# A change to a kernel

A Trainium2 kernel in raw Bass. Each change is traced through the code before it is run; then its result is given, and at the end why.

## The inputs

The reference program's inputs, by name, type and shape:

~~~text
x: float32 [8, 512, 1024]
ctx_2048: float32 [8, 512, 1024]
L0_xattn_theta_w: float32 [256, 512]
L0_xattn_theta_b: float32 [256]
L0_xattn_phi_w: float32 [256, 512]
L0_xattn_phi_b: float32 [256]
L0_xattn_g_w: float32 [256, 512]
L0_xattn_g_b: float32 [256]
L0_xattn_w_w: float32 [512, 256]
L0_xattn_w_b: float32 [512]
L0_xattn_bn_gamma: float32 [512]
L0_xattn_bn_beta: float32 [512]
L0_xattn_bn_mean: float32 [512]
L0_xattn_bn_var: float32 [512]
~~~

## The kernel

This version passes the check below.

~~~python
from contextlib import ExitStack
import concourse.bass as bass
from concourse import mybir
P = 128
BANKS = 8
BANK = 512
def xattn(nc, x, ctx_in, theta_wT, phi_wT, g_w, w_wT, columns, rows, out):
    f32 = mybir.dt.float32
    f32r = mybir.dt.float32r
    ALU = mybir.AluOpType
    ACT = mybir.ActivationFunctionType
    B, C, N = x.shape
    CI = theta_wT.shape[1]
    CB, IB, NB = C // P, CI // P, N // P
    NH = N // BANK
    Q = 32
    QUARTERS = P // Q
    NQ = N // QUARTERS
    EPS = 1e-5
    SLOTS = 4
    OUTS = CB * NH
    BW = P + 2
    RING = 3
    V_BANK = BANKS - CB
    WARM_UP = 8
    THETA_B, PHI_B, G_B = 0, IB, 2 * IB
    W_B, MEAN, BETA, GAMMA, VAR = (3 * IB + n * CB for n in range(5))
    COLS = columns.shape[1]
    TASKS = (["S0", "S1", "S2", "S3", "theta0", "mirror0", "mirror1", "theta1"]
             + ["T0", "T1", "T2", "T3", "L0", "L1", "theta2", "theta3"] + [f"out{n}" for n in range(OUTS)])
    PER_BATCH = len(TASKS)
    def done(b, task):
        return PER_BATCH * b + BANKS + TASKS.index(task) + 1
    def half_of(n):
        return n // (2 * NH) * 2 + n % 2, n // 2 % NH
    def reusable(b, task):
        return done(b, task) - BANKS
    S_BLOCKS = [slice(0, 3), slice(1, 4), slice(2, 4), slice(0, 4, 3)]
    WHOLE = [(slice(1, 3), slice(1, 3)), (slice(2, 4), slice(1, 3)), (slice(3, 4), slice(1, 2)), (slice(0, 1), slice(0, 1))]
    MIRRORS = [[(0, 1), (0, 2), (1, 2)], [(1, 3), (2, 3), (3, 0)]]
    with ExitStack() as ctx:
        def sb(name, shape, dt=f32):
            return ctx.enter_context(nc.sbuf_tensor(name, shape, dt))
        def sem(name):
            return ctx.enter_context(nc.semaphore(name))
        Z = sb("Z", [P, C // Q, NQ])
        X = sb("X", [P, CB, N])
        XH, XL = sb("XH", [P, CB, N], f32r), sb("XL", [P, CB, N], f32r)
        ZTH, ZTL = sb("ZTH", [P, NB, CB, BW], f32r), sb("ZTL", [P, NB, CB, BW], f32r)
        ring = sb("ring", [P, RING, C])
        full = sb("full", [P, CB, CB, P])
        SH, SL = sb("SH", [P, CB, CB, P], f32r), sb("SL", [P, CB, CB, P], f32r)
        thH, thL = sb("thH", [P, IB, N], f32r), sb("thL", [P, IB, N], f32r)
        TH, TL = sb("TH", [P, CB, CI], f32r), sb("TL", [P, CB, CI], f32r)
        LH, LL = sb("LH", [P, IB, C], f32r), sb("LL", [P, IB, C], f32r)
        stage = sb("stage", [P, SLOTS, BANK])
        phiT = sb("phiT", [P, CB, CI])
        phiTH, phiTL = sb("phiTH", [P, CB, CI], f32r), sb("phiTL", [P, CB, CI], f32r)
        thetaTH, thetaTL = sb("thetaTH", [P, CB, CI], f32r), sb("thetaTL", [P, CB, CI], f32r)
        VH, VL = sb("VH", [P, CB, C], f32r), sb("VL", [P, CB, C], f32r)
        cols = sb("cols", [P, COLS])
        phi_b_row = sb("phi_b_row", [P, CI])
        h_row = sb("h_row", [P, C])
        ident = sb("ident", [P, P])
        ones = sb("ones", [P, P])
        zsum = sb("zsum", [P, CB])
        phi_sum_parts = sb("phi_sum_parts", [P, CI])
        phi_sum = sb("phi_sum", [P, IB])
        shift = sb("shift", [P, CB])
        scale = sb("scale", [P, CB])
        newton = sb("newton", [P, 3, CB])
        full_rows = full[:, :, :, :].rearrange("p a b c -> p a (b c)")
        T_full = full_rows[:, 0:2, :].rearrange("p a (b i) -> p (a b) i", i=CI)
        L_full = full_rows[:, 2:4, :]
        gw_raw, wwT_raw = stage[:, 0:IB, :], stage[:, IB:2 * IB, :]
        h_parts = full_rows[:, 0:IB, :]
        thetaT_raw = full_rows[:, 2:4, :].rearrange("p a (b i) -> p (a b) i", i=CI)
        bank = [ctx.enter_context(nc.psum_tensor(f"bank{i}", [P, BANK], f32)) for i in range(BANKS)]
        def bank_of(task):
            return bank[TASKS.index(task) % BANKS]
        params_loaded, thetaT_loaded, phiT_loaded = sem("params_loaded"), sem("thetaT_loaded"), sem("phiT_loaded")
        slot_moved = [sem(f"slot_moved{i}") for i in range(SLOTS)]
        z_loaded = [sem(f"z_loaded{a}") for a in range(QUARTERS)]
        x_loaded = [sem(f"x_loaded{j}") for j in range(CB)]
        ident_zeroed, ident_made, ones_made = sem("ident_zeroed"), sem("ident_made"), sem("ones_made")
        var_ready, rooted, chained = sem("var_ready"), sem("rooted"), sem("chained")
        scales_made, h_parts_step = sem("scales_made"), sem("h_parts_step")
        z_half_loaded = [sem(f"z_half_loaded{a}") for a in range(QUARTERS)]
        scaled = sem("scaled")
        v_rounded, w_rounded = sem("v_rounded"), sem("w_rounded")
        theta_w_split, phi_w_split = sem("theta_w_split"), sem("phi_w_split")
        filled, drained = sem("filled"), sem("drained")
        zt_made, zt_rounded, zt_split = sem("zt_made"), sem("zt_rounded"), sem("zt_split")
        x_rounded, x_split = sem("x_rounded"), sem("x_split")
        s_rounded, mirror_rounded, theta_rounded = sem("s_rounded"), sem("mirror_rounded"), sem("theta_rounded")
        parts_step, phi_summed = sem("parts_step"), sem("phi_summed")
        t_rounded, t_split, l_rounded, l_split = sem("t_rounded"), sem("t_split"), sem("l_rounded"), sem("l_split")
        PARTS = ((0, 0), (0, 1), (1, 0))
        ZT, XX, SS, THETA, TT, LX = (ZTH, ZTL), (XH, XL), (SH, SL), (thH, thL), (TH, TL), (LH, LL)
        THETA_W, PHI_W, VV = (thetaTH, thetaTL), (phiTH, phiTL), (VH, VL)
        def ring_blocks(n):
            return ring[:, n % RING, :].rearrange("p (a c) -> p a c", c=P)
        def s_row(t, i):
            return t[:, i, S_BLOCKS[i], :]
        def s_bank(i):
            n = len(range(CB)[S_BLOCKS[i]])
            return bank_of(f"S{i}")[:, 0:n * BW].rearrange("p (a c) -> p a c", c=BW)
        def mirrored(t, n):
            bk = bank_of(f"mirror{n}")[:, 0:3 * P].rearrange("p (a c) -> p a c", c=P)
            if n == 0:
                return (t[:, 1:3, 0, :], bk[:, 0:2, :]), (t[:, 2, 1, :], bk[:, 2, :])
            return (t[:, 3, 1:3, :], bk[:, 0:2, :]), (t[:, 0, 3, :], bk[:, 2, :])
        block = ctx.enter_context(nc.Block())
        @block.sync
        def _(sp):
            def load_z(b):
                for a in range(QUARTERS):
                    sp.dma_start(Z[a * Q:(a + 1) * Q, :, :],
                                 ctx_in[b, :, a * NQ:(a + 1) * NQ].rearrange("(g q) n -> q g n", q=Q)
                                 ).then_inc(z_loaded[a], 16)
            def load_x(b, j):
                sp.dma_start(X[:, j, :], x[b, j * P:(j + 1) * P, :]).then_inc(x_loaded[j], 16)
            def store(b, n):
                j, h = half_of(n)
                sp.dma_start(out[b, j * P:(j + 1) * P, h * BANK:(h + 1) * BANK],
                             stage[:, n % SLOTS, :]).then_inc(slot_moved[n % SLOTS], 16)
            def load_weights_of_v(m):
                sp.dma_start(gw_raw[:, m, :], g_w[m * P:(m + 1) * P, :]).then_inc(slot_moved[m], 16)
                sp.dma_start(wwT_raw[:, m, :], w_wT[m * P:(m + 1) * P, :]).then_inc(slot_moved[IB + m], 16)
            def load_first_z(half, loaded):
                for a in range(QUARTERS):
                    at = half * NQ // 2
                    sp.dma_start(Z[a * Q:(a + 1) * Q, :, at:at + NQ // 2],
                                 ctx_in[0, :, a * NQ + at:a * NQ + at + NQ // 2].rearrange("(g q) n -> q g n", q=Q)
                                 ).then_inc(loaded[a], 16)
            load_weights_of_v(0)
            sp.dma_start(cols[:, :], columns).then_inc(params_loaded, 16)
            load_first_z(0, z_half_loaded)
            load_weights_of_v(1)
            load_first_z(1, z_loaded)
            sp.dma_start(thetaT_raw, theta_wT.rearrange("(a p) i -> p a i", p=P)).then_inc(thetaT_loaded, 16)
            load_x(0, 0)
            load_x(0, 1)
            sp.dma_start(phiT[:, :, :], phi_wT.rearrange("(a p) i -> p a i", p=P)).then_inc(phiT_loaded, 16)
            sp.dma_start(phi_b_row[:, :], rows.to_broadcast([P, CI])).then_inc(phiT_loaded, 16)
            load_x(0, 2)
            load_x(0, 3)
            with sp.Fori(0, B - 1) as b:
                sp.wait_ge(zt_made, NB * b + NB)
                load_z(b + 1)
                for n in range(OUTS):
                    sp.wait_ge(drained, done(b, f"out{n}"))
                    store(b, n)
                    j, h = half_of(n)
                    if h == NH - 1:
                        load_x(b + 1, j)
            for n in range(OUTS):
                sp.wait_ge(drained, done(B - 1, f"out{n}"))
                store(B - 1, n)
            for i in range(SLOTS):
                sp.wait_ge(slot_moved[i], 16 * (1 + B * OUTS // SLOTS))
        @block.gpsimd
        def _(pool):
            nc.gpsimd.memset(ident[:, :], 0.0).then_inc(ident_zeroed, 1)
            nc.gpsimd.memset(ones[:, :], 1.0).then_inc(ones_made, 1)
            pool.wait_ge(ident_zeroed, 1)
            nc.gpsimd.affine_select(out=ident[:, :], in_=ident[:, :], compare_op=ALU.not_equal, fill=1.0, base=0,
                                    pattern=[[-1, P]], channel_multiplier=1).then_inc(ident_made, 1)
            pool.wait_ge(params_loaded, 16)
            for m in range(IB):
                pool.wait_ge(slot_moved[IB + m], 16)
                nc.gpsimd.tensor_scalar(h_parts[:, m, :], wwT_raw[:, m, :], cols[:, G_B + m:G_B + m + 1], None,
                                        ALU.mult).then_inc(h_parts_step, 1)
            pool.wait_ge(h_parts_step, IB)
            nc.gpsimd.tensor_tensor(h_parts[:, 0, :], h_parts[:, 0, :], h_parts[:, 1, :],
                                    ALU.add).then_inc(h_parts_step, 1)
            for n, (lowest, raw, high, split) in enumerate(((thetaTL, thetaT_raw, thetaTH, theta_w_split),
                                                            (phiTL, phiT, phiTH, phi_w_split))):
                pool.wait_ge(w_rounded, n + 1)
                nc.gpsimd.tensor_tensor(lowest[:, :, :], raw[:, :, :], high[:, :, :].bitcast(f32),
                                        ALU.subtract).then_inc(split, 1)
        @block.scalar
        def _(act):
            def round_zt(b, n):
                act.wait_ge(zt_made, NB * b + n + 1)
                nc.scalar.copy(ZTH[:, n, :, 0:P], ring_blocks(n)).then_inc(zt_rounded, 1)
            def round_x(b, j):
                act.wait_ge(x_loaded[j], 16 * b + 16)
                nc.scalar.copy(XH[:, j, :], X[:, j, :]).then_inc(x_rounded, 1)
            def round_s(b, i):
                act.wait_ge(filled, done(b, f"S{i}"))
                blocks, at = WHOLE[i]
                nc.scalar.copy(zsum[:, i:i + 1], s_bank(i)[:, 0, P:P + 1])
                nc.scalar.copy(full[:, i, blocks, :], s_bank(i)[:, at, 0:P])
                nc.scalar.copy(s_row(SH, i), s_bank(i)[:, :, 0:P]).then_inc(s_rounded, 1)
            def round_theta(b, n):
                m, h = n % IB, n // IB
                act.wait_ge(filled, done(b, f"theta{n}"))
                nc.scalar.activation(thH[:, m, h * BANK:(h + 1) * BANK], bank_of(f"theta{n}")[:, :],
                                     ACT.Identity, bias=cols[:, THETA_B + m:THETA_B + m + 1]).then_inc(theta_rounded, 1)
            def round_mirror(b, n):
                act.wait_ge(filled, done(b, f"mirror{n}"))
                for place, made in mirrored(SH, n):
                    last = nc.scalar.copy(place, made)
                last.then_inc(mirror_rounded, 1)
            def round_t(b, i):
                act.wait_ge(drained, done(b, f"T{i}"))
                nc.scalar.copy(TH[:, i, :], T_full[:, i, :]).then_inc(t_rounded, 1)
            def round_l(b, m):
                act.wait_ge(drained, done(b, f"L{m}"))
                nc.scalar.copy(LH[:, m, :], L_full[:, m, :]).then_inc(l_rounded, 1)
            def scale_out(b, n):
                j, _ = half_of(n)
                act.wait_ge(filled, done(b, f"out{n}"))
                act.wait_ge(slot_moved[n % SLOTS], 16 * (OUTS // SLOTS) * b + 16 * (n // SLOTS + 1))
                nc.scalar.activation(stage[:, n % SLOTS, :], bank_of(f"out{n}")[:, :], ACT.Identity,
                                     bias=shift[:, j:j + 1], scale=scale[:, j:j + 1]).then_inc(scaled, 1)
            def batch(b, last):
                def round_next_zt(n):
                    if not last:
                        round_zt(b + 1, n)
                round_s(b, 0)
                round_x(b, 0)
                round_x(b, 1)
                round_s(b, 1)
                round_x(b, 2)
                round_x(b, 3)
                round_s(b, 2)
                round_s(b, 3)
                round_next_zt(0)
                round_next_zt(1)
                round_theta(b, 0)
                round_mirror(b, 0)
                round_mirror(b, 1)
                round_theta(b, 1)
                for i in range(CB):
                    round_t(b, i)
                    if i < CB - 1:
                        round_next_zt(2 + i)
                round_next_zt(5)
                round_next_zt(6)
                round_next_zt(7)
                round_l(b, 0)
                round_l(b, 1)
                round_theta(b, 2)
                round_theta(b, 3)
                for n in range(OUTS):
                    scale_out(b, n)
            act.wait_ge(var_ready, 1)
            nc.scalar.activation(newton[:, 1, :], newton[:, 0, :], ACT.Sqrt).then_inc(rooted, 1)
            for n in range(NB):
                round_zt(0, n)
            act.wait_ge(filled, BANKS)
            nc.scalar.copy(h_row[:, :], bank[V_BANK - 1][:, :]).then_inc(drained, 1)
            act.wait_ge(thetaT_loaded, 16)
            nc.scalar.copy(thetaTH[:, :, :], thetaT_raw).then_inc(w_rounded, 1)
            act.wait_ge(phiT_loaded, 32)
            nc.scalar.copy(phiTH[:, :, :], phiT[:, :, :]).then_inc(w_rounded, 1)
            for i in range(CB):
                nc.scalar.copy(VH[:, i, :], bank[V_BANK + i][:, :]).then_inc(v_rounded, 1)
            act.wait_ge(theta_w_split, 1)
            act.wait_ge(scales_made, 1)
            with act.Fori(0, B - 1) as b:
                batch(b, False)
            batch(B - 1, True)
        @block.vector
        def _(dve):
            links = [0]
            def link(instruction):
                links[0] += 1
                instruction.then_inc(chained, 1)
                dve.wait_ge(chained, links[0])
            def low(dst, whole, high):
                return nc.vector.tensor_tensor(dst, whole, high.bitcast(f32), ALU.subtract)
            def make_zt(b, n, first=False):
                if not first:
                    dve.wait_ge(zt_split, NB * b + n - RING + 1)
                nc.vector.transpose(ring[:, n % RING, :].rearrange("p (g q) -> p g q", q=Q),
                                    Z[:, :, n * Q:(n + 1) * Q]).then_inc(zt_made, 1)
            def split_zt(b, n):
                dve.wait_ge(zt_rounded, NB * b + n + 1)
                low(ZTL[:, n, :, 0:P], ring_blocks(n), ZTH[:, n, :, 0:P]).then_inc(zt_split, 1)
            def split_x(b, j):
                dve.wait_ge(x_rounded, CB * b + j + 1)
                low(XL[:, j, :], X[:, j, :], XH[:, j, :]).then_inc(x_split, 1)
            def split_s(b, i):
                dve.wait_ge(s_rounded, CB * b + i + 1)
                low(s_row(SL, i), s_bank(i)[:, :, 0:P], s_row(SH, i)).then_inc(drained, 1)
            def sum_phi(b, j):
                if j == 0:
                    nc.vector.tensor_scalar(phi_sum_parts[:, :], phiT[:, 0, :], zsum[:, 0:1], None,
                                            ALU.mult).then_inc(parts_step, 1)
                    return
                dve.wait_ge(parts_step, CB * b + j)
                nc.vector.scalar_tensor_tensor(out=phi_sum_parts[:, :], in0=phiT[:, j, :], scalar=zsum[:, j:j + 1],
                                               in1=phi_sum_parts[:, :], op0=ALU.mult,
                                               op1=ALU.add).then_inc(parts_step, 1)
            def split_theta(b, n):
                m, h = n % IB, n // IB
                part = slice(h * BANK, (h + 1) * BANK)
                dve.wait_ge(theta_rounded, IB * NH * b + n + 1)
                nc.vector.scalar_tensor_tensor(out=thL[:, m, part], in0=bank_of(f"theta{n}")[:, :],
                                               scalar=cols[:, THETA_B + m:THETA_B + m + 1],
                                               in1=thH[:, m, part].bitcast(f32),
                                               op0=ALU.add, op1=ALU.subtract).then_inc(drained, 1)
            def split_mirror(b, n):
                dve.wait_ge(mirror_rounded, 2 * b + n + 1)
                for (place, made), (high, _) in zip(mirrored(SL, n), mirrored(SH, n)):
                    last = low(place, made, high)
                last.then_inc(drained, 1)
            def whole_t(b, i):
                dve.wait_ge(filled, done(b, f"T{i}"))
                if i == CB - 1:
                    nc.vector.scalar_tensor_tensor(out=phi_sum[:, :], in0=cols[:, PHI_B:PHI_B + IB], scalar=float(N),
                                                   in1=bank_of(f"T{i}")[:, CI:CI + IB],
                                                   op0=ALU.mult, op1=ALU.add).then_inc(phi_summed, 1)
                nc.vector.scalar_tensor_tensor(out=T_full[:, i, :], in0=phi_b_row[:, :], scalar=zsum[:, i:i + 1],
                                               in1=bank_of(f"T{i}")[:, 0:CI],
                                               op0=ALU.mult, op1=ALU.add).then_inc(drained, 1)
            def split_t(b, i):
                dve.wait_ge(t_rounded, CB * b + i + 1)
                low(TL[:, i, :], T_full[:, i, :], TH[:, i, :]).then_inc(t_split, 1)
            def whole_l(b, m):
                dve.wait_ge(filled, done(b, f"L{m}"))
                nc.vector.scalar_tensor_tensor(out=L_full[:, m, :], in0=h_row[:, :], scalar=phi_sum[:, m:m + 1],
                                               in1=bank_of(f"L{m}")[:, :],
                                               op0=ALU.mult, op1=ALU.add).then_inc(drained, 1)
            def split_l(b, m):
                dve.wait_ge(l_rounded, IB * b + m + 1)
                low(LL[:, m, :], L_full[:, m, :], LH[:, m, :]).then_inc(l_split, 1)
            def add_up(b, n):
                j, h = half_of(n)
                dve.wait_ge(scaled, OUTS * b + n + 1)
                nc.vector.tensor_tensor(stage[:, n % SLOTS, :], stage[:, n % SLOTS, :],
                                        X[:, j, h * BANK:(h + 1) * BANK], ALU.add).then_inc(drained, 1)
            def batch(b, last):
                def make_next_zt(n):
                    if last:
                        return
                    if n == 0:
                        for a in range(QUARTERS):
                            dve.wait_ge(z_loaded[a], 16 * b + 32)
                    make_zt(b + 1, n)
                def split_next_zt(n):
                    if not last:
                        split_zt(b + 1, n)
                split_s(b, 0)
                sum_phi(b, 0)
                split_x(b, 0)
                split_x(b, 1)
                split_s(b, 1)
                sum_phi(b, 1)
                split_x(b, 2)
                split_x(b, 3)
                split_s(b, 2)
                sum_phi(b, 2)
                split_s(b, 3)
                sum_phi(b, 3)
                make_next_zt(0)
                make_next_zt(1)
                split_theta(b, 0)
                split_mirror(b, 0)
                split_mirror(b, 1)
                split_next_zt(0)
                split_next_zt(1)
                split_theta(b, 1)
                whole_t(b, 0)
                make_next_zt(2)
                split_t(b, 0)
                whole_t(b, 1)
                make_next_zt(3)
                split_t(b, 1)
                whole_t(b, 2)
                split_next_zt(2)
                make_next_zt(4)
                split_t(b, 2)
                whole_t(b, 3)
                split_t(b, 3)
                for n in (5, 6, 7):
                    split_next_zt(n - 2)
                    make_next_zt(n)
                dve.wait_ge(phi_summed, b + 1)
                whole_l(b, 0)
                whole_l(b, 1)
                split_l(b, 0)
                split_l(b, 1)
                split_next_zt(6)
                split_next_zt(7)
                split_theta(b, 2)
                split_theta(b, 3)
                for n in range(OUTS):
                    add_up(b, n)
            dve.wait_ge(params_loaded, 16)
            v, root, r = (newton[:, n, :] for n in range(3))
            nc.vector.tensor_scalar(v, cols[:, VAR:VAR + CB], EPS, None, ALU.add).then_inc(var_ready, 1)
            for t, value in ((ZTH, 1.0), (ZTL, 0.0)):
                nc.vector.memset(t[:, :, :, P:BW].bitcast(f32), value)
            dve.wait_ge(rooted, 1)
            link(nc.vector.reciprocal(r, root))
            link(nc.vector.tensor_tensor(root, r, r, ALU.mult))
            link(nc.vector.tensor_tensor(root, root, v, ALU.mult))
            link(nc.vector.tensor_scalar(root, root, -0.5, 1.5, ALU.mult, ALU.add))
            link(nc.vector.tensor_tensor(r, r, root, ALU.mult))
            link(nc.vector.tensor_tensor(r, r, cols[:, GAMMA:GAMMA + CB], ALU.mult))
            link(nc.vector.tensor_tensor(shift[:, :], cols[:, W_B:W_B + CB], cols[:, MEAN:MEAN + CB], ALU.subtract))
            link(nc.vector.tensor_tensor(shift[:, :], shift[:, :], r, ALU.mult))
            link(nc.vector.tensor_tensor(shift[:, :], shift[:, :], cols[:, BETA:BETA + CB], ALU.add))
            nc.vector.tensor_scalar(scale[:, :], r, 1.0 / N, None, ALU.mult).then_inc(scales_made, 1)
            for n in range(NB + 1):
                if n < NB:
                    for a in range(QUARTERS):
                        if n == 0:
                            dve.wait_ge(z_half_loaded[a], 16)
                        if n == NB // 2:
                            dve.wait_ge(z_loaded[a], 16)
                    make_zt(0, n, first=n < RING)
                if n > 0:
                    split_zt(0, n - 1)
            for i in range(CB):
                if i == 0:
                    dve.wait_ge(drained, V_BANK)
                dve.wait_ge(v_rounded, i + 1)
                low(VL[:, i, :], bank[V_BANK + i][:, :], VH[:, i, :]).then_inc(drained, 1)
            with dve.Fori(0, B - 1) as b:
                batch(b, False)
            batch(B - 1, True)
        @block.tensor
        def _(pe):
            def product(dst, blocks):
                for n, (stationary, moving) in enumerate(blocks):
                    for q, (s, m) in enumerate(PARTS):
                        last = nc.tensor.matmul(dst, stationary(s), moving(m), start=(n == 0 and q == 0),
                                                stop=(n == len(blocks) - 1 and q == len(PARTS) - 1))
                return last
            def gram(b, i):
                pe.wait_ge(drained, reusable(b, f"S{i}"))
                for n in range(NB):
                    if i == 0:
                        pe.wait_ge(zt_split, NB * b + n + 1)
                    for q, (s, m) in enumerate(PARTS):
                        mm = nc.tensor.matmul(s_bank(i), ZT[s][:, n, i, 0:P], ZT[m][:, n, S_BLOCKS[i], :],
                                              start=(n == 0 and q == 0), stop=(n == NB - 1 and q == 2))
                mm.then_inc(filled, 1)
            def theta(b, n):
                m, h = n % IB, n // IB
                pe.wait_ge(drained, reusable(b, f"theta{n}"))
                product(bank_of(f"theta{n}")[:, :],
                        [(lambda s, j=j: THETA_W[s][:, j, m * P:(m + 1) * P],
                          lambda q, j=j: XX[q][:, j, h * BANK:(h + 1) * BANK]) for j in range(CB)]).then_inc(filled, 1)
            def mirror(b, n):
                pe.wait_ge(drained, reusable(b, f"mirror{n}"))
                pe.wait_ge(drained, done(b, f"S{MIRRORS[n][-1][0]}"))
                for q, (i, j) in enumerate(MIRRORS[n]):
                    mm = nc.tensor.transpose(bank_of(f"mirror{n}")[:, q * P:(q + 1) * P],
                                             full[:, i, j, :], ident[:, :])
                mm.then_inc(filled, 1)
            def batch(b):
                for i in range(CB):
                    gram(b, i)
                pe.wait_ge(theta_w_split, 1)
                pe.wait_ge(x_split, CB * b + CB)
                theta(b, 0)
                mirror(b, 0)
                mirror(b, 1)
                theta(b, 1)
                pe.wait_ge(phi_w_split, 1)
                for i in range(CB):
                    if i < 2:
                        pe.wait_ge(drained, done(b, f"mirror{i}"))
                    mm = product(bank_of(f"T{i}")[:, 0:CI],
                                 [(lambda s, j=j: SS[s][:, j, i, :],
                                   lambda q, j=j: PHI_W[q][:, j, :]) for j in range(CB)])
                    if i == CB - 1:
                        pe.wait_ge(parts_step, CB * b + CB)
                        for m in range(IB):
                            mm = nc.tensor.matmul(bank_of(f"T{i}")[:, CI + m:CI + m + 1],
                                                  phi_sum_parts[:, m * P:(m + 1) * P], ones[:, 0:1],
                                                  start=True, stop=True)
                    mm.then_inc(filled, 1)
                pe.wait_ge(drained, reusable(b, "L1"))
                for j in range(CB):
                    pe.wait_ge(t_split, CB * b + j + 1)
                    for m in range(IB):
                        for q, (s, v) in enumerate(PARTS):
                            mm = nc.tensor.matmul(bank_of(f"L{m}")[:, :], TT[s][:, j, m * P:(m + 1) * P],
                                                  VV[v][:, j, :], start=(j == 0 and q == 0), stop=(j == CB - 1 and q == 2))
                        if j == CB - 1:
                            mm.then_inc(filled, 1)
                theta(b, 2)
                theta(b, 3)
                for n in range(OUTS):
                    pe.wait_ge(drained, reusable(b, f"out{n}"))
                    if n == 0:
                        pe.wait_ge(l_split, IB * b + IB)
                    if n == 2:
                        pe.wait_ge(drained, done(b, "theta3"))
                    j, h = half_of(n)
                    product(bank_of(f"out{n}")[:, :],
                            [(lambda s, m=m: LX[s][:, m, j * P:(j + 1) * P],
                              lambda q, m=m: THETA[q][:, m, h * BANK:(h + 1) * BANK]) for m in range(IB)]).then_inc(filled, 1)
            pe.wait_ge(ones_made, 1)
            for n in range(WARM_UP):
                mm = nc.tensor.matmul(bank[0][:, 0:P], ones[:, :], ones[:, :], start=True, stop=True)
            mm.then_inc(drained, V_BANK - 1)
            for m in range(IB):
                pe.wait_ge(slot_moved[m], 16)
                pe.wait_ge(slot_moved[IB + m], 16)
                for i in range(CB):
                    mm = nc.tensor.matmul(bank[V_BANK + i][:, :], gw_raw[:, m, i * P:(i + 1) * P], wwT_raw[:, m, :],
                                          start=(m == 0), stop=(m == IB - 1))
                    if m == IB - 1:
                        mm.then_inc(filled, 1)
            pe.wait_ge(h_parts_step, IB + 1)
            nc.tensor.matmul(bank[V_BANK - 1][:, :], ones[:, :], h_parts[:, 0, :], start=True, stop=True
                             ).then_inc(filled, V_BANK)
            pe.wait_ge(ident_made, 1)
            with pe.Fori(0, B - 1) as b:
                batch(b)
            batch(B - 1)
def kernel(**inputs):
    import numpy as np
    import concourse.bacc as bacc
    from concourse.bass_utils import run_bass_kernel_spmd
    def of(name):
        return np.ascontiguousarray(inputs[name])
    def blocks(name):
        return of(f"L0_xattn_{name}").reshape(-1, P).T
    x = of("x")
    columns = np.concatenate([blocks(n) for n in
                              ("theta_b", "phi_b", "g_b", "w_b", "bn_mean", "bn_beta", "bn_gamma", "bn_var")], axis=1)
    rows = of("L0_xattn_phi_b")[None, :]
    arrays = {
        "x": x,
        "ctx": of("ctx_2048"),
        "theta_wT": np.ascontiguousarray(of("L0_xattn_theta_w").T),
        "phi_wT": np.ascontiguousarray(of("L0_xattn_phi_w").T),
        "g_w": of("L0_xattn_g_w"),
        "w_wT": np.ascontiguousarray(of("L0_xattn_w_w").T),
        "columns": np.ascontiguousarray(columns),
        "rows": np.ascontiguousarray(rows),
    }
    nc = bacc.Bacc("TRN2", target_bir_lowering=False, num_devices=1)
    args = [nc.dram_tensor(f"{name}_dram", a.shape, mybir.dt.from_np(a.dtype), kind="ExternalInput").ap()
            for name, a in arrays.items()]
    args.append(nc.dram_tensor("out_dram", x.shape, mybir.dt.from_np(x.dtype), kind="ExternalOutput").ap())
    xattn(nc, *args)
    r = run_bass_kernel_spmd(nc, [{f"{name}_dram": a for name, a in arrays.items()}], core_ids=[0])
    return r.results[0]["out_dram"]
~~~

## The check

Each version is built for the chip and then run in the instruction-level simulator with its race detector on. The run must end, and the outputs must be finite and agree with the reference within bounds. A version can fail by a data race, a semaphore race, a deadlock, NaN or inf, wrong values, a read of memory that it has not written, or a refusal by the build. The simulator fills memory that was never written with NaN and refuses most reads of bytes that still belong to an earlier tile.

## Change 1, to the kernel above

~~~diff
--- before.py
+++ after.py
@@ -19,6 +19,7 @@
     EPS = 1e-5
     SLOTS = 4
     OUTS = CB * NH
+    FOLD_STEPS = 2 * QUARTERS + 1
     BW = P + 2
     RING = 3
     V_BANK = BANKS - CB
@@ -65,13 +66,17 @@
         ones = sb("ones", [P, P])
         zsum = sb("zsum", [P, CB])
         phi_sum_parts = sb("phi_sum_parts", [P, CI])
+        quarter_sums = sb("quarter_sums", [P, CI // Q])
+        phi_b_folded = sb("phi_b_folded", [Q, CI // Q])
         phi_sum = sb("phi_sum", [P, IB])
         shift = sb("shift", [P, CB])
         scale = sb("scale", [P, CB])
-        newton = sb("newton", [P, 3, CB])
         full_rows = full[:, :, :, :].rearrange("p a b c -> p a (b c)")
         T_full = full_rows[:, 0:2, :].rearrange("p a (b i) -> p (a b) i", i=CI)
         L_full = full_rows[:, 2:4, :]
+        phi_sum_turned = full_rows[:, CB - 1, P:P + CI]
+        folded = phi_sum_parts[0:Q, 0:QUARTERS * CI // Q].rearrange("q (a g) -> q a g", a=QUARTERS)
+        newton = phi_sum_parts[:, 0:3 * CB].rearrange("p (n j) -> p n j", j=CB)
         gw_raw, wwT_raw = stage[:, 0:IB, :], stage[:, IB:2 * IB, :]
         h_parts = full_rows[:, 0:IB, :]
         thetaT_raw = full_rows[:, 2:4, :].rearrange("p a (b i) -> p (a b) i", i=CI)
@@ -93,7 +98,8 @@
         zt_made, zt_rounded, zt_split = sem("zt_made"), sem("zt_rounded"), sem("zt_split")
         x_rounded, x_split = sem("x_rounded"), sem("x_split")
         s_rounded, mirror_rounded, theta_rounded = sem("s_rounded"), sem("mirror_rounded"), sem("theta_rounded")
-        parts_step, phi_summed = sem("parts_step"), sem("phi_summed")
+        parts_step, turned, quarters_summed = sem("parts_step"), sem("turned"), sem("quarters_summed")
+        fold_step = sem("fold_step")
         t_rounded, t_split, l_rounded, l_split = sem("t_rounded"), sem("t_split"), sem("l_rounded"), sem("l_split")
         PARTS = ((0, 0), (0, 1), (1, 0))
         ZT, XX, SS, THETA, TT, LX = (ZTH, ZTL), (XH, XL), (SH, SL), (thH, thL), (TH, TL), (LH, LL)
@@ -179,6 +185,33 @@
                 pool.wait_ge(w_rounded, n + 1)
                 nc.gpsimd.tensor_tensor(lowest[:, :, :], raw[:, :, :], high[:, :, :].bitcast(f32),
                                         ALU.subtract).then_inc(split, 1)
+            by_block = phi_b_folded[:, :].rearrange("q (m s) -> q m s", s=QUARTERS)
+            pool.wait_ge(phi_w_split, 1)
+            for s in range(QUARTERS):
+                if s > 0:
+                    pool.wait_ge(fold_step, s)
+                nc.gpsimd.tensor_scalar(by_block[:, :, s], cols[s * Q:(s + 1) * Q, PHI_B:PHI_B + IB], float(N), None,
+                                        ALU.mult).then_inc(fold_step, 1)
+            def fold(b):
+                pool.wait_ge(quarters_summed, b + 1)
+                for a in range(QUARTERS):
+                    pool.wait_ge(fold_step, FOLD_STEPS * b + QUARTERS + a)
+                    if a == 0:
+                        nc.gpsimd.tensor_tensor(folded[:, a, :], quarter_sums[0:Q, :], phi_b_folded[:, :],
+                                                ALU.add).then_inc(fold_step, 1)
+                    else:
+                        nc.gpsimd.tensor_tensor(folded[:, a, :], quarter_sums[a * Q:(a + 1) * Q, :],
+                                                ones[a * Q:(a + 1) * Q, 0:CI // Q], ALU.mult).then_inc(fold_step, 1)
+                pool.wait_ge(fold_step, FOLD_STEPS * b + 2 * QUARTERS)
+                nc.gpsimd.tensor_tensor(folded[:, 0:2, :], folded[:, 0:2, :], folded[:, 2:4, :],
+                                        ALU.add).then_inc(fold_step, 1)
+                pair = folded[:, 0:2, :].rearrange("q a (m s) -> q a m s", s=QUARTERS)
+                for s in range(QUARTERS):
+                    pool.wait_ge(fold_step, FOLD_STEPS * b + 2 * QUARTERS + 1 + s)
+                    nc.gpsimd.tensor_tensor(phi_sum[s * Q:(s + 1) * Q, :], pair[:, 0, :, s], pair[:, 1, :, s],
+                                            ALU.add).then_inc(fold_step, 1)
+            with pool.Fori(0, B) as b:
+                fold(b)
         @block.scalar
         def _(act):
             def round_zt(b, n):
@@ -295,6 +328,13 @@
                 nc.vector.scalar_tensor_tensor(out=phi_sum_parts[:, :], in0=phiT[:, j, :], scalar=zsum[:, j:j + 1],
                                                in1=phi_sum_parts[:, :], op0=ALU.mult,
                                                op1=ALU.add).then_inc(parts_step, 1)
+            def turn_phi_sum(b):
+                dve.wait_ge(parts_step, CB * b + CB)
+                nc.vector.transpose(phi_sum_turned, phi_sum_parts[:, :]).then_inc(turned, 1)
+            def sum_quarters(b):
+                dve.wait_ge(turned, b + 1)
+                nc.vector.tensor_reduce(quarter_sums[:, :], phi_sum_turned.rearrange("p (g q) -> p g q", q=Q),
+                                        mybir.AxisListType.X, ALU.add).then_inc(quarters_summed, 1)
             def split_theta(b, n):
                 m, h = n % IB, n // IB
                 part = slice(h * BANK, (h + 1) * BANK)
@@ -310,10 +350,6 @@
                 last.then_inc(drained, 1)
             def whole_t(b, i):
                 dve.wait_ge(filled, done(b, f"T{i}"))
-                if i == CB - 1:
-                    nc.vector.scalar_tensor_tensor(out=phi_sum[:, :], in0=cols[:, PHI_B:PHI_B + IB], scalar=float(N),
-                                                   in1=bank_of(f"T{i}")[:, CI:CI + IB],
-                                                   op0=ALU.mult, op1=ALU.add).then_inc(phi_summed, 1)
                 nc.vector.scalar_tensor_tensor(out=T_full[:, i, :], in0=phi_b_row[:, :], scalar=zsum[:, i:i + 1],
                                                in1=bank_of(f"T{i}")[:, 0:CI],
                                                op0=ALU.mult, op1=ALU.add).then_inc(drained, 1)
@@ -357,7 +393,9 @@
                 split_s(b, 3)
                 sum_phi(b, 3)
                 make_next_zt(0)
+                turn_phi_sum(b)
                 make_next_zt(1)
+                sum_quarters(b)
                 split_theta(b, 0)
                 split_mirror(b, 0)
                 split_mirror(b, 1)
@@ -379,7 +417,7 @@
                 for n in (5, 6, 7):
                     split_next_zt(n - 2)
                     make_next_zt(n)
-                dve.wait_ge(phi_summed, b + 1)
+                dve.wait_ge(fold_step, FOLD_STEPS * b + QUARTERS + FOLD_STEPS)
                 whole_l(b, 0)
                 whole_l(b, 1)
                 split_l(b, 0)
@@ -470,12 +508,6 @@
                     mm = product(bank_of(f"T{i}")[:, 0:CI],
                                  [(lambda s, j=j: SS[s][:, j, i, :],
                                    lambda q, j=j: PHI_W[q][:, j, :]) for j in range(CB)])
-                    if i == CB - 1:
-                        pe.wait_ge(parts_step, CB * b + CB)
-                        for m in range(IB):
-                            mm = nc.tensor.matmul(bank_of(f"T{i}")[:, CI + m:CI + m + 1],
-                                                  phi_sum_parts[:, m * P:(m + 1) * P], ones[:, 0:1],
-                                                  start=True, stop=True)
                     mm.then_inc(filled, 1)
                 pe.wait_ge(drained, reusable(b, "L1"))
                 for j in range(CB):
~~~

### Trace

1. Hunks in order.
 - `FOLD_STEPS = 2 * QUARTERS + 1` = 9.
 - New tensors `quarter_sums` [128, 8] and `phi_b_folded` [32, 8]. The tensor `newton` goes. New views: `phi_sum_turned` on `full`, and `folded` and `newton` on `phi_sum_parts`.
 - Semaphore `phi_summed` is replaced by `turned`, `quarters_summed` and `fold_step`.
 - GpSimd gains four `tensor_scalar` into `phi_b_folded`, then a `Fori(0, B)` of nine instructions.
 - VectorE gains `turn_phi_sum` and `sum_quarters`. `whole_t` loses the `phi_sum` write, and the wait before `whole_l` changes.
 - TensorE loses two one-column matmuls into T3's bank and the `parts_step` wait.

2. Space. The printed sizes give CB=4, IB=2, NB=8, so C=512, CI=256, N=1024. In bytes per partition:
 - Z 16384 and X, XH, XL 49152: 65536.
 - ZTH and ZTL, 2 × 8×4×130×4: 33280, reaching 98816.
 - ring 6144, full 8192, SH/SL 16384, thH/thL 16384: 145920.
 - TH/TL 8192, LH/LL 8192, stage 8192: 170496.
 - phiT 4096, its split 8192, theta split 8192, VH/VL 16384: 207360.
 - small tensors before: 104+1024+2048+512+512+16+1024+8+16+16+48 = 5328, total 212688.
 
 The Trainium skill's SBUF page leaves about 208 KiB = 212992 usable. The change removes 48 and adds 32+32, giving 212704. If each tensor were rounded up to 32 bytes, `newton` took 64 and the new pair takes 64, so that total (212800) does not move. It fits.

3. Counting `fold_step`. Setup gives one increment for each s in 0..3, each preceded by a wait for s: value 4. In `fold(0)` the waits are 4, 5, 6, 7, and the value becomes 8. The pair add waits for 9·0+8 = 8 and gives 9. The last loop waits for 9, 10, 11, 12 and ends at 13. VectorE waits for 0+4+9 = 13. For b=1 the first wait is 9+4 = 13 and the end is 22, which is VectorE's 9+4+9. For b=B−1 the end is 9B+4, the same formula. Only GpSimd increments it, and each increment is chained behind the previous one, so no wait can be met by the wrong set.

4. Do the loop counts match across engines? `quarters_summed` rises once per VectorE batch, and the batches are B−1 in the loop plus one after it: B. GpSimd runs `Fori(0, B)`: B. `turned` also rises once per batch and is waited at b+1. `parts_step` rises four per batch, and `turn_phi_sum` waits for 4b+4. No dangling count.

5. Can the engines block each other? VectorE reaches `sum_quarters` without needing GpSimd's fold. GpSimd's setup waits for `phi_w_split`, its own increment, after `w_rounded` 2 from ScalarE, whose copies come before its batches. VectorE's wait for 13 comes after its own `quarters_summed`. TensorE's L products need `t_split`, issued before that wait. No cycle.

6. Is the arithmetic right? The 32×32 block transpose gives turned[32a+i, 32g+j] = parts[32a+j, 32g+i]. Reducing over the innermost q gives quarter_sums[32a+i, g] = the sum over quarter a of column 32g+i. `folded[i, a, g]` collects the four quarters, and the multiply by `ones` copies. The pair add forms quarters 0+2 and 1+3, and the last adds finish. Column 32g+i with g=4m+s is 128m+32s+i, so it belongs at phi_sum[32s+i, m]. The code writes `phi_sum[s * Q:(s + 1) * Q, :]` from `pair[:, 0, :, s]`: equal. The bias is phi_b_folded[i, 4m+s] = N·cols[32s+i, PHI_B+m], the same index, added once at a=0. All is f32.

7. The alias `phi_sum_turned` is `full` row 3, columns 128..383, that is blocks (3,1) and (3,2). Does anything live there? `WHOLE[3]` writes block (3,0) only. Mirrors read (0,1),(0,2),(1,2),(1,3),(2,3),(3,0). `T_full` is rows 0–1. `thetaT_raw` covers row 3, and its last reader is the GpSimd split. ScalarE waits for `theta_w_split` before its batches, and VectorE's `s_rounded` wait carries that. `L_full[:, 1, :]` covers it too: `whole_l(b,1)` writes it after the `fold_step` wait, hence after `sum_quarters` read it. In the next batch `turn_phi_sum` overwrites it. ScalarE's `round_l` read is closed by the `l_rounded` wait in `split_l`. VectorE's own `split_l` read is closed through `l_split`, which TensorE waits before `out0`, leading to `filled`, `scaled`, and VectorE's `add_up` wait. Closed.

8. The alias `newton`, 12 columns of `phi_sum_parts`. Setup uses are linked, ScalarE's root is waited through `rooted`, and the unlinked last reader increments `scales_made`. ScalarE waits for that before `round_s(0,0)`, and `sum_phi(0,0)` follows the `s_rounded` wait. Ordered.

9. The alias `folded`, partitions 0–31, columns 0–31 of `phi_sum_parts`. GpSimd overwrites them after `quarters_summed`. The transpose that read them is complete because `sum_quarters` waits for `turned`. The next write, `sum_phi(b+1,0)`, follows VectorE's wait for 9b+13, after all folds. The same wait protects `quarter_sums` from its rewrite.

10. `phi_sum` rewritten by `fold(b+1)` while `whole_l(b)` reads? `whole_l` increments `drained`, ScalarE's `round_l` waits for it, and VectorE's `split_l` waits for `l_rounded`, long before `quarters_summed` of b+1. Ordered.

11. GpSimd's reads. The Trainium skill's GPSIMD page warns that consecutive Pool instructions do not order different cores, and the folds move between partition ranges. Every new instruction waits for its predecessor's `fold_step`. `ones` was written by GpSimd's own memset, and it never waits for `ones_made`. TensorE does, and `filled`, ScalarE, VectorE and `quarters_summed` carry that back before the read at a=1. `cols` is covered by `params_loaded`.

12. Operand legality. No PSUM operand reaches GpSimd. Both inputs of each two-input instruction start in the same quadrant (`quarter_sums` and `ones` at a·32, the pair at 0). Outputs start in another quadrant, at a multiple of 32; the Trainium skill does not say whether GpSimd may shift partitions from input to output, so a build refusal keeps some weight. The shapes [32,8], [32,2,8] and [32,2] agree, and partition is dim 0 everywhere. VectorE's transpose has both dims divisible by 32.

13. Removed waits. TensorE's `parts_step` wait guarded only its read of `phi_sum_parts`, now gone. `zsum` is rewritten by `round_s(b+1)`: the `sum_phi` reads are completed by `turn_phi_sum`'s wait before any later `drained` increment that ScalarE waits for. Bank T3 keeps its columns 0–255 with an unchanged `filled`.

14. Weighing. Counts, values, aliases and space all close. The riskiest new access is GpSimd's write into `folded`, over bytes VectorE accumulates in the next batch; `dve.wait_ge(fold_step, FOLD_STEPS * b + QUARTERS + FOLD_STEPS)` closes it. The residual doubt is the partition shift on GpSimd. The forecast is a pass.

Verdict before the run: it passes the check (chance of passing: 87 in 100).

### Result

The version passed the check.

## Why change 1 passed

A near version failed with a data race:

~~~text
RaceCondition: Serialization hazard (Pool instruction with Q7 core 2 reading SBUF partitions 32-47 then Pool instruction with Q7 core 0 reading SBUF partitions 32-47): the earlier instruction is Pool instruction #14 and engine Pool is only synchronized with Pool instructions through #12 when the current instruction issues; two Q7 cores both reading, or both writing, the same 16 SBUF partitions at the same time can corrupt data and hang the Pool engine (seen on trn2 hardware). Make the Pool engine wait for the earlier instruction's completion before it issues the current one.
Earlier instruction:
[cut]
~~~

From that version to this one (the hunks that bear on the fault; 4 others are left out):

~~~diff
--- before.py
+++ after.py
@@ -186,28 +186,29 @@
                 nc.gpsimd.tensor_tensor(lowest[:, :, :], raw[:, :, :], high[:, :, :].bitcast(f32),
                                         ALU.subtract).then_inc(split, 1)
-            nc.gpsimd.tensor_scalar(cols[:, PHI_B:PHI_B + IB], cols[:, PHI_B:PHI_B + IB], float(N), None,
-                                    ALU.mult).then_inc(fold_step, 1)
+            by_block = phi_b_folded[:, :].rearrange("q (m s) -> q m s", s=QUARTERS)
+            pool.wait_ge(phi_w_split, 1)
+            for s in range(QUARTERS):
+                if s > 0:
+                    pool.wait_ge(fold_step, s)
+                nc.gpsimd.tensor_scalar(by_block[:, :, s], cols[s * Q:(s + 1) * Q, PHI_B:PHI_B + IB], float(N), None,
+                                        ALU.mult).then_inc(fold_step, 1)
             def fold(b):
-                steps = [1]
-                def step(instruction):
-                    steps[0] += 1
-                    instruction.then_inc(fold_step, 1)
-                def all_written():
-                    pool.wait_ge(fold_step, FOLD_STEPS * b + steps[0])
                 pool.wait_ge(quarters_summed, b + 1)
                 for a in range(QUARTERS):
-                    step(nc.gpsimd.tensor_copy(folded[:, a, :], quarter_sums[a * Q:(a + 1) * Q, :]))
-                all_written()
-                step(nc.gpsimd.tensor_tensor(folded[:, 0:2, :], folded[:, 0:2, :], folded[:, 2:4, :], ALU.add))
-                all_written()
-                step(nc.gpsimd.tensor_tensor(folded[:, 0, :], folded[:, 0, :], folded[:, 1, :], ALU.add))
-                all_written()
-                sums = folded[:, 0, :].rearrange("q (m s) -> q m s", s=QUARTERS)
-                for g in range(QUARTERS):
-                    step(nc.gpsimd.tensor_copy(phi_sum_of_z[g * Q:(g + 1) * Q, :], sums[:, :, g]))
-                all_written()
-                assert steps[0] == FOLD_STEPS + 1
-                nc.gpsimd.tensor_tensor(phi_sum[:, :], phi_sum_of_z[:, :], cols[:, PHI_B:PHI_B + IB],
-                                        ALU.add).then_inc(phi_summed, 1)
+                    pool.wait_ge(fold_step, FOLD_STEPS * b + QUARTERS + a)
+                    if a == 0:
+                        nc.gpsimd.tensor_tensor(folded[:, a, :], quarter_sums[0:Q, :], phi_b_folded[:, :],
+                                                ALU.add).then_inc(fold_step, 1)
+                    else:
+                        nc.gpsimd.tensor_tensor(folded[:, a, :], quarter_sums[a * Q:(a + 1) * Q, :],
+                                                ones[a * Q:(a + 1) * Q, 0:CI // Q], ALU.mult).then_inc(fold_step, 1)
+                pool.wait_ge(fold_step, FOLD_STEPS * b + 2 * QUARTERS)
+                nc.gpsimd.tensor_tensor(folded[:, 0:2, :], folded[:, 0:2, :], folded[:, 2:4, :],
+                                        ALU.add).then_inc(fold_step, 1)
+                pair = folded[:, 0:2, :].rearrange("q a (m s) -> q a m s", s=QUARTERS)
+                for s in range(QUARTERS):
+                    pool.wait_ge(fold_step, FOLD_STEPS * b + 2 * QUARTERS + 1 + s)
+                    nc.gpsimd.tensor_tensor(phi_sum[s * Q:(s + 1) * Q, :], pair[:, 0, :, s], pair[:, 1, :, s],
+                                            ALU.add).then_inc(fold_step, 1)
             with pool.Fori(0, B) as b:
                 fold(b)
~~~

The change could most easily have broken on GpSimd, where an operand that starts at partition 32 follows one that starts at 0. Pool cores are counted from the operand's start: partitions 32–47 belong to core 2 in a full 128-partition read and to core 0 in a slice that starts at 32.

The rule comes from the message: two Q7 cores must not both read, or both write, the same 16 partitions at once, so the later instruction waits for the earlier one's completion.

The near version went from the 128-partition `phiTL` split to a 128-partition `tensor_scalar` on `cols`, then to four unwaited `tensor_copy` reads of `quarter_sums`. The only wait, on `quarters_summed`, needs neither 128-partition instruction to be complete. The pair is likely one of those two (core 2) and the a=1 copy (core 0); the cut message does not name it.

Here `pool.wait_ge(phi_w_split, 1)` finishes the split before `cols[s * Q:(s + 1) * Q, ...]` is read. `pool.wait_ge(fold_step, s)` separates the setup slices, and the `fold_step` waits in `fold` separate the rest. Without these lines, this version was not run. The pass settles nothing about the chip.

The trace in hindsight. The forecast was right. Step 11 came nearest with the `fold_step` chain, but its reason was ordering between writes and later reads; two cores reading the same partitions was not examined.

Step 11, "Every new instruction waits for its predecessor's `fold_step`", is false: the s=0 `tensor_scalar` waits for `phi_w_split` instead.

Step 3, "each preceded by a wait for s", is false: `if s > 0` gives three waits for four increments; its value 4 holds.

Step 12, "Outputs start in another quadrant", is false for a=0, the pair add and s=0, which start at 0 on both sides.

The result settles step 12's doubt: the build accepts the GpSimd partition shift. The space sum, 212704, recounts. No step rested on left-out lines.

To carry over. When GpSimd work is added on partition slices with different starts, list for each instruction which core touches each 16 partitions, counted from the operand's start. Then find the completion wait against every earlier Pool instruction whose different core reads, or writes, the same ones, full-width predecessors included.
